# A change to a kernel

A Trainium2 kernel in raw Bass. Each change is traced through the code before it is run; then its result is given, and at the end why.

## The inputs

From the reference program:

~~~python
kernel_name = 'mk_prb_d1_jaxref_r2_d10c29'
_drawn_inputs = setup_inputs
def setup_inputs(seed: int=0):
    np.random.seed(seed)
    _w = jnp.asarray
    def _L0_attn_setup():
        import jax, jax.numpy as jnp
        import numpy as np
        B, S, D, H = (4, 1024, 512, 16)
        HD = D // H
        key = jax.random.key(seed)
        ks = jax.random.split(key, 5)
        s = 1.0 / np.sqrt(D)
        return {'x': jax.random.normal(ks[0], (B, S, D), dtype=jnp.float32), 'W_attn': jax.random.normal(ks[1], (D, 3 * D), dtype=jnp.float32) * s, 'b_attn': jnp.zeros((3 * D,), dtype=jnp.float32), 'W_proj': jax.random.normal(ks[2], (D, D), dtype=jnp.float32) * s, 'b_proj': jnp.zeros((D,), dtype=jnp.float32)}
    _L0_attn_in = _L0_attn_setup()
    def _L0_ffn_setup():
        import jax, jax.numpy as jnp
        import numpy as np
        BLOCK = 16
        _GRID = jnp.array([0.0, 0.5, 1.0, 1.5, 2.0, 3.0, 4.0, 6.0], dtype=jnp.float32)
        _MID = jnp.array([0.25, 0.75, 1.25, 1.75, 2.5, 3.5, 5.0], dtype=jnp.float32)
        def fp4_quant_dequant(x):
            shape = x.shape
            xb = x.reshape(shape[:-1] + (shape[-1] // BLOCK, BLOCK))
            scale = jnp.max(jnp.abs(xb), axis=-1, keepdims=True) / 6.0
            scale = jnp.maximum(scale, jnp.float32(1e-12))
            xn = xb / scale
            idx = jnp.searchsorted(_MID, jnp.abs(xn))
            q = _GRID[idx] * jnp.sign(xn) * scale
            return q.reshape(shape)
        def fp4_linear(x, w):
            xq = fp4_quant_dequant(x)
            wq = fp4_quant_dequant(w)
            return jnp.einsum('bsk,nk->bsn', xq, wq)
        key = jax.random.key(seed)
        k1, k2, k3, k4 = jax.random.split(key, 4)
        H, I = (512, 1408)
        x = jax.random.normal(k1, (4, 2048, H), dtype=jnp.float32)
        w_gate = jax.random.normal(k2, (I, H), dtype=jnp.float32) * 0.02
        w_up = jax.random.normal(k3, (I, H), dtype=jnp.float32) * 0.02
        w_down = jax.random.normal(k4, (H, I), dtype=jnp.float32) * 0.02
        return {'x': x, 'w_gate': w_gate, 'w_up': w_up, 'w_down': w_down}
    _L0_ffn_in = _L0_ffn_setup()
    _d = {'L0_attn_x': _L0_attn_in['x'], 'L0_attn_W_attn': _L0_attn_in['W_attn'], 'L0_attn_b_attn': _L0_attn_in['b_attn'], 'L0_attn_W_proj': _L0_attn_in['W_proj'], 'L0_attn_b_proj': _L0_attn_in['b_proj'], 'L0_ffn_w_gate': _L0_ffn_in['w_gate'], 'L0_ffn_w_up': _L0_ffn_in['w_up'], 'L0_ffn_w_down': _L0_ffn_in['w_down']}
    _x0 = _d['L0_attn_x']
    _d['L0_attn_x'] = jax.random.normal(jax.random.fold_in(jax.random.key(seed), 1), (8, 1024, 512), dtype=_x0.dtype)
    del _x0
    return _d
def setup_inputs(seed=0):
    import zlib
    import numpy as np
    out = dict(_drawn_inputs(seed))
    spreads = {'L0_attn_b_attn': (0.0, 0.1), 'L0_attn_b_proj': (0.0, 0.1)}
    factors = {}
    for name, (base, spread) in spreads.items():
        noise = np.random.default_rng([zlib.crc32(name.encode()), seed]).standard_normal(out[name].shape)
        drawn = base * np.exp(spread * noise) if base else spread * noise
        out[name] = jnp.asarray(drawn.astype(out[name].dtype))
    for name, factor in factors.items():
        out[name] = (out[name] * factor).astype(out[name].dtype)
    return out
~~~

## The kernel

This version passes the check below. Parts that the changes do not touch are left out, as marked.

~~~python
from contextlib import ExitStack
import concourse.bass as bass
from concourse import mybir
P = 128
ALU = mybir.AluOpType
ACT = mybir.ActivationFunctionType
AX = mybir.AxisListType
F32 = mybir.dt.float32
F32R = mybir.dt.float32r
BF16 = mybir.dt.bfloat16
HEADS = 16
EPS = 1e-5
MASKED = -1e30
BLK = 16
ROUND = float(2 ** 22)
# ... lines 16 to 20 left out
    def after(self, name, shape, dt=F32):
# ... lines 22 to 31 left out
def attention(nc, ctx, banks, memory, shared, x, w_attn, b_attn, w_proj, b_proj, w_gate, w_up, w_down, qk_scratch, ones_scratch,
              inv_scratch, acc, wq):
    B, S, D = x.shape
    HD = D // HEADS
    KC = D // P
# ... lines 37 to 40 left out
    HP = 2 * HD
    QC = 512
# ... lines 43 to 45 left out
    SCALE = float(HD) ** -0.5
    KS = 3 * HD
    KM = KS + 2
# ... lines 49 to 52 left out
    ST_RING, SLOTS, XR = 3, 4, 4
    RINGED = 5
# ... lines 55 to 66 left out
    TILES = 2 * ST
    TILE = [(h, q) for h in range(2) for t in range(ST // 2) for q in (ST // 2 + t, ST // 2 - 1 - t)]
    SHARE = [2, 3, 3, 2, 2, 2, 2, 0]
    M_UNIT = 2
    EARLY = TILES - sum(SHARE[:M_UNIT + 1])
    DEN_UNIT = 1
    Y_UNIT = ST - 1
    def beside(p, u):
        first = TILES + EARLY + p * TILES + sum(SHARE[:u])
        return [divmod(n, TILES) for n in range(first, first + SHARE[u]) if n < PAIRS * TILES]
    AHEAD = 2 * NQ
    QK = [(g, r, c) for c in range(NQ) for g in range(AHEAD // 2) for r in range(2)]
    QK += [(g, r, c) for g in range(AHEAD // 2, G) for r in range(2) for c in range(NQ)]
    GROUP0 = max(i for i, (g, _, _) in enumerate(QK) if g == 0) + 1
# ... lines 81 to 85 left out
    DN = {use: i for i, use in enumerate(DENSE)}
# ... lines 87 to 89 left out
    F = w_gate.shape[0]
    FC = F // P
# ... lines 92 to 97 left out
    NB = D // BLK
    sb = memory.after
    def sem(name):
        return ctx.enter_context(nc.semaphore(name))
# ... lines 102 to 122 left out
    ident = sb("ident", [P, P])
# ... lines 124 to 127 left out
    shared.xsc = sb("xsc", [P, 3, D // BLK])
    ps_s = banks.enter_context(nc.psum_tensor("ps_s", [P, S], F32))
    ps_st = banks.enter_context(nc.psum_tensor("ps_st", [P, ST_RING, 512], F32))
    ps_y = banks.enter_context(nc.psum_tensor("ps_y", [P, QC], F32))
    ps_dense = banks.enter_context(nc.psum_tensor("ps_dense", [P, 2, 512], F32))
# ... lines 133 to 199 left out
    def v_head(t, p, h):
        first = (2 * p + h) * HD
        return v[:, t, first:first + HD]
# ... lines 203 to 206 left out
    def exps(kt):
        cols = (ST - kt) * P
        a = pt[:, PT0[kt]:PT0[kt] + 2 * cols] if kt < RINGED else tail[:, TAIL0[kt]:TAIL0[kt] + 2 * cols]
# ... lines 210 to 214 left out
    def y_rows(h, s):
        first = (h + 2 * s) * HD
        return slice(first, first + HD)
    def y_cols(kt, s):
        return slice(parity_tiles(kt, s) // 2 * P, QC)
# ... lines 220 to 230 left out
    LINKS = 5
    def turn(b, i):
        return b * PER_BATCH + i
    def unit_of(b, rest, i):
        if rest is None:
            return LEFT[i]
        matrix, first = rest
        return [(GATE, b), (DOWN, b), (UP, b), (matrix, b + first)][i]
# ... lines 239 to 252 left out
    FIRST = {half: n for n, half in enumerate(HALVES)}
    NEEDS = {("QK", i): (c + 1) * PER for i, (_, _, c) in enumerate(QK)}
# ... lines 255 to 259 left out
    def batches_and_rest(eng, body):
        for first, end, matrix, unit in REST:
            with eng.Fori(first, end) as b:
                body(b, False, (matrix, unit - first))
        body(B - 1, True, None)
    def sync(sp):
# ... lines 266 to 286 left out
        def body(b, final, rest):
# ... lines 288 to 303 left out
            def stack_loads(p):
                g, o = p * 2 // HG, p * 2 % HG * HD
                loads = [(stack(p)[j * HD:(j + 1) * HD, 2 * r:2 * r + 2],
                          qk_scratch[r, part, g, o:o + HP].rearrange("(h d) n -> d h n", h=2))
                         for r, parts in ((0, (0, 1, 0)), (1, (0, 0, 1))) for j, part in enumerate(parts)]
# ... lines 309 to 321 left out
            for i, (g, r, c) in enumerate(QK):
# ... lines 323 to 363 left out
            for p in range(PAIRS):
# ... lines 365 to 370 left out
                if p == PAIRS - 3:
                    if final:
                        shared.load_first(sp)
# ... lines 374 to 384 left out
    def gpsimd(pool):
        pool.memset(ident[:, :], 0.0)
# ... lines 387 to 393 left out
        for m in (ident, identb):
# ... lines 395 to 400 left out
        def inv_std(b, t, n=1):
            pool.wait_ge(bn_tile, ONE + b * ST + t + n)
            var = mv[:, t:t + n, 1]
            nc.gpsimd.tensor_tensor(var, var, eps[:, :].to_broadcast([P, n]), ALU.add).then_inc(var_eps, n)
# ... lines 405 to 407 left out
        def body(b, final):
            for t in range(XR, ST):
                inv_std(b, t)
            def x_and_bias(t):
                pool.wait_ge(res_in[t % 2], ONE + b * (ST // 2) * DMA + (t // 2 + 1) * DMA)
                nc.gpsimd.tensor_tensor(res[:, t % 2], res[:, t % 2], bp[:, :], ALU.add).then_inc(o_res, 1)
            def sum_up(p, kt):
# ... lines 415 to 418 left out
                cols = slice(kt * P, S)
# ... lines 420 to 422 left out
                elif kt == 1:
                    nc.gpsimd.tensor_tensor(both[:, :, cols], exps(0)[:, :, cols], exps(1), ALU.add).then_inc(summed_up, 1)
                else:
                    nc.gpsimd.tensor_tensor(both[:, :, cols], both[:, :, cols], exps(kt), ALU.add).then_inc(summed_up, 1)
# ... lines 427 to 439 left out
    def vector(dve):
# ... lines 441 to 445 left out
        for k in range(KC):
            nc.vector.tensor_scalar(yt[:, k, 0:P], ident[:, :], 0.0, bvc[:, k:k + 1], ALU.mult, ALU.add).then_inc(bias_cols, 1)
# ... lines 448 to 459 left out
        def low_of_x(b, t):
            dve.wait_ge(t_hi, ONE + b * ST + t + 1)
            cols = slice(t * P, (t + 1) * P)
            nc.vector.tensor_tensor(arena[:, 1, :, cols], x_bank(t).rearrange("p (k n) -> p k n", k=KC),
                                    arena[:, 0, :, cols].bitcast(F32), ALU.subtract).then_inc(t_lo, 1)
# ... lines 465 to 469 left out
        nc.vector.tensor_tensor(bp[:, :], ps_y[:, :], bp[:, :], ALU.add).then_inc(bias_sum, 1)
        for t in range(XR):
            low_of_x(0, t)
        def body(b, final):
# ... lines 474 to 499 left out
            def divide(p):
# ... lines 501 to 505 left out
                first = p % 2 * HP
                for s in range(2):
                    rows = slice(s * HP, (s + 1) * HP)
                    nc.vector.tensor_tensor(by_tile(yt[first:first + HP, p // 2])[:, s::2], by_tile(y_bank(p)[rows]),
                                            by_tile(ob[rows, 0]), ALU.mult).then_inc(y_div, 1)
            def add(k):
                if k >= 2:
                    dve.wait_ge(o_out[k % 2], ONE + b * (ST // 2) * DMA + (k // 2) * DMA)
                elif k == 0:
                    dve.wait_ge(y_div, ONE + b * PAIRS * 2 + PAIRS * 2)
                dve.wait_ge(o_res, ONE + b * ST + k + 1)
                filled(dve, b, "P", k)
                nc.vector.tensor_tensor(ob[:, k % 2], bank("P", k), res[:, k % 2], ALU.add).then_inc(o_sum, 1)
            def low_of_qk(i):
                g, r, c = QK[i]
                dve.wait_ge(qk_hi, ONE + b * NQK + i + 1)
                nc.vector.scalar_tensor_tensor(out=stage[:, i % 2, 1].bitcast(F32R), in0=bank("QK", i),
                                               scalar=bqk[:, r * G + g:r * G + g + 1],
                                               in1=stage[:, i % 2, 0], op0=ALU.add,
# ... lines 525 to 528 left out
            def link(n, step, ins):
                ins.then_inc(q_chain, 1)
                dve.wait_ge(q_chain, ONE + n * LINKS + step)
            def wide(a):
                return a.unsqueeze(2).to_broadcast([P, NB, BLK])
            def in_blocks(a):
                return a.rearrange("p (n k) -> p n k", k=BLK)
# ... lines 536 to 544 left out
            def round_unit(i):
# ... lines 546 to 548 left out
                link(n, 5, nc.vector.scalar_tensor_tensor(out=d, in0=a, scalar=1.5 * ROUND, in1=t, op0=ALU.max, op1=ALU.add))
                nc.vector.scalar_tensor_tensor(out=d, in0=a, scalar=1.5 * ROUND, in1=d, op0=ALU.max,
# ... lines 551 to 562 left out
            aside = {("QK", 0): [(stats, b, 4)], ("QK", 1): [(norm, b, 4), (stats, b, 5)],
                     ("QK", 2): [(norm, b, 5), (stats, b, 6)], ("QK", 3): [(norm, b, 6), (stats, b, 7)],
                     ("V", 0): [(norm, b, 7), (keep,)]}
            for use in PROJ:
# ... lines 567 to 572 left out
                for step, *args in aside.get(use, []):
# ... lines 574 to 597 left out
            for p in range(PAIRS):
                for u in range(ST):
# ... lines 600 to 612 left out
                    if p == PAIRS - 1 and u == M_UNIT:
                        if final:
                            shared.quantise_first(dve)
# ... lines 616 to 626 left out
            else:
                shared.low_of_first(dve)
            one, two = beside_projection(final)
            for k in range(ST):
                add(k)
# ... lines 632 to 644 left out
    def scalar(act):
# ... lines 646 to 656 left out
        def body(b, final, rest):
            def magnitudes(i):
                n = turn(b, i)
                act.wait_ge(q_t, ONE + n + 1)
                nc.scalar.activation(unit_space[i % 2][:, 2], unit_space[i % 2][:, 1], ACT.Abs, scale=ROUND).then_inc(q_abs, 1)
# ... lines 662 to 700 left out
            for p in range(PAIRS):
                if final:
                    shared.load_gate_up(act, p)
                for kt in range(ST):
                    if final and p == PAIRS - 1 and kt == RINGED:
                        shared.abs_first(act)
# ... lines 707 to 709 left out
                    elif kt < RINGED and p:
                        last = RINGED - 1 if kt == 1 else kt
                        act.wait_ge(pv_done, ONE + b * PAIRS * ST + (p - 1) * ST + last + 1)
                        act.wait_ge(summed_up, ONE + b * SUMS + (p - 1) * RINGED + FREED[last])
# ... lines 714 to 719 left out
                    for i, (h, q, n) in enumerate(PARTS[kt]):
                        w = p * NPARTS + PART0[kt] + i
                        act.wait_ge(st_full, ONE + b * PAIRS * NPARTS + w + 1)
                        nc.scalar.activation(exps(kt)[:, h, q - kt * P:q - kt * P + n], ps_st[:, w % ST_RING, 0:n], ACT.Exp,
                                             scale=SCALE).then_inc(st_exp, 1)
# ... lines 725 to 730 left out
            else:
                for half in range(2):
                    act.dma_start(shared.wd[:, half, 0:DOWN_READY].bitcast(F32),
                                  wq[half, :, 2 * FC:2 * FC + DOWN_READY]).then_inc(wd_in, DMA)
                shared.high_of_first(act)
            one, two = beside_projection(final)
            for k, t in enumerate(OUT):
# ... lines 738 to 753 left out
    def tensor(pe):
# ... lines 755 to 757 left out
        for k in range(KC):
            pe.wait_ge(bias_cols, k + 1)
            last = nc.tensor.matmul(ps_y[:, :], yt[:, k, 0:P], wp[:, k, :], start=k == 0, stop=k == KC - 1)
        last.then_inc(bias_full, 1)
        def transpose_x(b, t):
            pe.wait_ge(t_lo, ONE + b * ST + max(t - ST_RING + 1, 0))
            pe.wait_ge(normed, ONE + b * ST + t + 1)
            for k in range(KC):
                last = nc.tensor.transpose(x_bank(t)[:, k * P:(k + 1) * P], xs[:, t % XR, k * P:(k + 1) * P],
                                           ident[:, :])
            last.then_inc(t_full, 1)
        for t in range(XR):
            transpose_x(0, t)
        def body(b, final):
# ... lines 772 to 779 left out
            def split_product(use, left, right):
                terms = [(k, lh, rh) for k in range(KC) for lh, rh in ((0, 0), (0, 1), (1, 0))]
                for n, (k, lh, rh) in enumerate(terms):
# ... lines 783 to 785 left out
                    last = nc.tensor.matmul(bank(*use), left(lh, k), right(rh, k), start=n == 0, stop=n == len(terms) - 1)
                last.then_inc(d_full, 1)
# ... lines 788 to 812 left out
            def maxima(p):
                pe.wait_ge(s_max, ONE + b * PAIRS * TILES + (p + 1) * TILES)
                nc.tensor.transpose(maxima_bank(p), mx[:, :], ident[:, :]).then_inc(m_full, 1)
            def transpose_unit(i):
# ... lines 817 to 819 left out
                for k in range(KC):
                    last = nc.tensor.transpose(ps_y[:, k * P:(k + 1) * P], unit_space[i % 2][:, 1, k * P:(k + 1) * P],
                                               ident[:, :])
                last.then_inc(q_full, 1)
            def transposed_scores(p, kt, i):
# ... lines 825 to 828 left out
                last = nc.tensor.matmul(ps_st[:, w % ST_RING, 0:n], stack(p)[0:KM, 2 + h, kt * P:(kt + 1) * P],
                                        stack(p)[0:KM, h, q:q + n], start=True, stop=not diagonal)
                if not diagonal:
                    last.then_inc(st_full, 1)
# ... lines 833 to 836 left out
            def times_v(p, kt):
# ... lines 838 to 840 left out
                for s in range(2):
                    if parity_tiles(kt, s) >= ST:
                        continue
                    for h in range(2):
                        last = nc.tensor.matmul(by_tile(y_bank(p)[y_rows(h, s), y_cols(kt, s)]), v_head(kt, p, h),
                                                exps_of_parity(kt, h, s), start=kt == 0, stop=kt == ST - 2 + s)
                last.then_inc(pv_done, 1)
            def denominators(p):
# ... lines 849 to 851 left out
                for kt in range(summed(p) - 1, ST):
                    for s in range(2):
                        if parity_tiles(kt, s) >= ST:
                            continue
                        for h in range(2):
                            if kt < summed(p):
                                src, cols = by_tile(sums(h))[:, s::2], slice(0, QC)
                            else:
                                src, cols = exps_of_parity(kt, h, s), y_cols(kt, s)
                            last = nc.tensor.matmul(by_tile(den_bank(p)[y_rows(h, s), cols]), ones[:, :], src,
                                                    start=kt < summed(p), stop=kt == ST - 2 + s)
                last.then_inc(den_full, 1)
# ... lines 864 to 925 left out
                    for n in tiles[ahead:]:
                        mask_scores(*n)
            for kt in range(RINGED, ST):
                times_v(PAIRS - 1, kt)
            denominators(PAIRS - 1)
            if not final:
                for t in range(XR - 1):
                    transpose_x(b + 1, t)
            else:
                shared.transpose_first(pe)
            def output(k, groups):
                t = OUT[k]
                for g in groups:
                    last = nc.tensor.matmul(bank("P", k), yt[:, g, t * P:(t + 1) * P], wp[:, g, :],
                                            start=g == 0, stop=g == G - 1)
                if g == G - 1:
                    last.then_inc(d_full, 1)
            pe.wait_ge(den_copy, ONE + b * NDEN + NDEN)
            for k in range(2):
                pe.wait_ge(y_div, ONE + b * PAIRS * 2 + (PAIRS - 2 + k) * 2)
                emptied("P", k)
                output(k, range(G - 1))
            if not final:
                transpose_x(b + 1, XR - 1)
            pe.wait_ge(y_div, ONE + b * PAIRS * 2 + PAIRS * 2)
            one, two = beside_projection(final)
            for k in range(ST):
                if k < 2:
                    output(k, [G - 1])
                else:
                    emptied("P", k)
                    output(k, range(G))
                if k == 3:
                    transpose_unit(one)
                if k == 5:
                    transpose_unit(two)
        batches(pe, body)
    def all_quantised(eng):
        for i in range(2):
            eng.wait_ge(q_out[i], ONE + (UNITS + 1 - i) // 2 * 2 * DMA)
    def all_added(eng):
        for i in range(2):
            eng.wait_ge(o_out[i], ONE + B * (ST // 2) * DMA)
    def projected(eng):
        eng.wait_ge(o_sum, ONE + B * ST)
    def x_read(eng):
        eng.wait_ge(t_lo, ONE + B * ST)
    shared.norm_stats, shared.ident = norm_stats, ident
    shared.wgu_in, shared.wd_in = wgu_in, wd_in
    shared.all_quantised, shared.all_added, shared.projected, shared.x_read = all_quantised, all_added, projected, x_read
    return sync, gpsimd, vector, scalar, tensor
def feed_forward(nc, ctx, memory, shared, x, F, acc, wq, out):
    N, D = x.shape
    KC, FC = D // P, F // P
    NT = N // P
    CH = [(f, min(512, F - f)) for f in range(0, F, 512)]
    TR = [(f, min(8, FC - f)) for f in range(0, FC, 8)]
    assert len(CH) == 3 and len(TR) == 2
    X_AT = FC * 3 * 2 // 3
    DMA = 16
    def sem(name):
        return ctx.enter_context(nc.semaphore(name))
    over = memory.over
    wgu = over("wgu", [P, 2, 2 * FC, D], F32R, "wa")
    wd = over("wd", [P, 2, FC, D], F32R, "arena", 2 * 2 * FC * D * 4 - 2 * KC * 3 * D * 4 - 2 * 4 * 2 * D * 4)
    xqt = over("xqt", [P, 2, KC, P], F32R, "v", 3 * D * 2 * 4)
    xt = over("xt", [P, D], F32, "xs")
    xq = over("xq", [P, D], F32, "xs", D * 4)
    xa = over("xa", [P, D], F32, "xs", 2 * D * 4)
    xd = over("xd", [P, D], F32, "xs", 3 * D * 4)
    h = over("h", [P, F], F32, "pt")
    ht = over("ht", [P, F], F32, "pt", F * 4)
    ha = over("ha", [P, F], F32, "pt", 2 * F * 4)
    hd = over("hd", [P, F], F32, "pt", 3 * F * 4)
    hs = over("hs", [P, 3, F // BLK], F32, "pt", 4 * F * 4)
    hqt = over("hqt", [P, 2, FC, P], F32R, "yt")
    at = over("at", [P, D], F32, "yt", 2 * FC * P * 4)
    ot = over("ot", [P, D], F32, "yt", 2 * FC * P * 4 + D * 4)
    silu = over("silu", [P, 3, 512], F32, "wp")
    ident, norm_stats, xsc = shared.ident, shared.norm_stats, shared.xsc
# ... lines 1006 to 1011 stand in the diff
    x_t, x_abs, x_q = sem("f_x_t"), sem("f_x_abs"), sem("f_x_q")
    h_t, h_abs, h_q = sem("f_h_t"), sem("f_h_abs"), sem("f_h_q")
    xt_full, xt_hi, xt_lo = sem("f_xt_full"), sem("f_xt_hi"), sem("f_xt_lo")
    ht_full, ht_hi, ht_lo = sem("f_ht_full"), sem("f_ht_hi"), sem("f_ht_lo")
    gu_full = sem("f_gu_full")
    s_done = sem("f_s_done")
    h_mul = sem("f_h_mul")
    o_full = sem("f_o_full")
    o_add = sem("f_o_add")
    def blocks(a):
        return a.rearrange("p (n k) -> p n k", k=BLK)
    def wide(a):
        return a.unsqueeze(2).to_broadcast([P, a.shape[1], BLK])
    LINKS = 5
    def quantise(chain, base, src, t, d, a, sc, scaled, absed, abs_value, done, free=lambda: None,
                 aside=lambda: None):
        step = [0]
        def link(ins):
            step[0] += 1
            ins.then_inc(chain, 1)
            nc.vector.wait_ge(chain, base + step[0])
        link(nc.vector.tensor_reduce(sc[:, 0], blocks(src), axis=AX.X, op=ALU.max, apply_absolute_value=True))
        link(nc.vector.tensor_scalar(sc[:, 1], sc[:, 0], 1.0 / 6.0, MIN_SCALE, ALU.mult, ALU.max))
        link(nc.vector.reciprocal(sc[:, 2], sc[:, 1]))
        link(nc.vector.tensor_scalar(sc[:, 2], sc[:, 2], TIE, None, ALU.mult))
        free()
        nc.vector.tensor_tensor(blocks(t), blocks(src), wide(sc[:, 2]), ALU.mult).then_inc(scaled, 1)
        aside()
        nc.vector.wait_ge(absed, abs_value)
        link(nc.vector.scalar_tensor_tensor(out=d, in0=a, scalar=1.5 * ROUND, in1=t, op0=ALU.max, op1=ALU.add))
        nc.vector.scalar_tensor_tensor(out=d, in0=a, scalar=1.5 * ROUND, in1=d, op0=ALU.max,
                                       op1=ALU.subtract).then_inc(done[0], 1)
# ... lines 1044 to 1049 stand in the diff
    def load_gate_up(act, p):
        half, first, units = PIECES[p]
        act.dma_start(wgu[:, half, first:first + units].bitcast(F32),
                      wq[half, :, first:first + units]).then_inc(shared.wgu_in, DMA)
    shared.load_gate_up = load_gate_up
    def sync(sp):
        def load_x(t):
            sp.dma_start(xt[:, :], x[bass.ds(t * P, P), :]).then_inc(x_in, DMA)
        def load_acc(t):
            sp.dma_start(at[:, :], acc[bass.ds(t * P, P), :]).then_inc(a_in, DMA)
        def store(t):
            sp.wait_ge(o_add, t + 1)
            sp.dma_start(out[bass.ds(t * P, P), :], ot[:, :]).then_inc(o_out, DMA)
        shared.all_quantised(sp)
        for half in range(2):
            sp.dma_start(wd[:, half, FC - 2:FC].bitcast(F32), wq[half, :, 3 * FC - 2:3 * FC]).then_inc(shared.wd_in, DMA)
        sp.wait_ge(x_t, 1)
        load_x(1)
        shared.all_added(sp)
        load_acc(0)
        for t in range(2, 4):
            sp.wait_ge(x_t, t)
            load_x(t)
        with sp.Fori(4, NT) as t:
            store(t - 4)
            load_acc(t - 3)
            sp.wait_ge(x_t, t)
            load_x(t)
        for t in range(NT - 4, NT):
            store(t)
            if t + 1 < NT:
                load_acc(t + 1)
        sp.wait_ge(o_out, NT * DMA)
    def load_first(sp):
        shared.x_read(sp)
        sp.dma_start(xt[:, :], x[0:P, :]).then_inc(x_in, DMA)
    shared.load_first = load_first
    def quantise_x(dve, t):
        dve.wait_ge(x_in, t * DMA + DMA)
        if not isinstance(t, int) or t:
            dve.wait_ge(xt_lo, t)
        nc.vector.tensor_scalar(xd[:, :], xt[:, :], norm_stats[:, bass.ds(t, 1), 0], norm_stats[:, bass.ds(t, 1), 1],
                                ALU.subtract, ALU.mult).then_inc(x_n, 1)
        dve.wait_ge(x_n, t + 1)
        quantise(x_chain, t * LINKS, xd[:, :], xq[:, :], xd[:, :], xa[:, :], xsc, x_t, x_abs, t + 1,
                 (x_d, t + 1, x_q))
    def low_of_x(dve, t):
        dve.wait_ge(xt_hi, t + 1)
        nc.vector.tensor_tensor(xqt[:, 1], ps[:, 2, 0].rearrange("p (k n) -> p k n", k=KC),
                                xqt[:, 0].bitcast(F32), ALU.subtract).then_inc(xt_lo, 1)
    def vector(dve):
        def quantise_h(t):
# ... lines 1102 to 1116 stand in the diff
            dve.wait_ge(a_in, t * DMA + DMA)
            dve.wait_ge(o_full, t + 1)
            if not isinstance(t, int) or t:
                dve.wait_ge(o_out, t * DMA)
            nc.vector.tensor_tensor(ot[:, :], ps_o[:, :], at[:, :], ALU.add).then_inc(o_add, 1)
        def step(t, first=False, second=False, last=False):
            if not first:
                quantise_h(t - 1)
            times_up(t, 0)
            times_up(t, 1)
            if not first and not second:
                add(t - 2)
            if not first:
                low_of_h(t - 1, 0)
# ... lines 1131 to 1138 stand in the diff
        step(1, second=True)
# ... lines 1140 to 1147 stand in the diff
    shared.quantise_first = lambda dve: quantise_x(dve, 0)
    shared.low_of_first = lambda dve: low_of_x(dve, 0)
    def abs_x(act, t):
        act.wait_ge(x_t, t + 1)
        nc.scalar.activation(xa[:, :], xq[:, :], ACT.Abs, scale=ROUND).then_inc(x_abs, 1)
    def high_of_x(act, t):
        act.wait_ge(xt_full, t + 1)
        nc.scalar.activation(xqt[:, 0], ps[:, 2, 0].rearrange("p (k n) -> p k n", k=KC), ACT.Copy).then_inc(xt_hi, 1)
    shared.abs_first = lambda act: abs_x(act, 0)
    shared.high_of_first = lambda act: high_of_x(act, 0)
    def scalar(act):
        def abs_h(t):
            act.wait_ge(h_t, t + 1)
            nc.scalar.activation(ha[:, :], ht[:, :], ACT.Abs, scale=ROUND).then_inc(h_abs, 1)
# ... lines 1162 to 1172 stand in the diff
                abs_h(t - 1)
            silu_of(t, 0)
            silu_of(t, 1)
            if not first:
                high_of_h(t - 1, 0)
                high_of_h(t - 1, 1)
            if not last:
                abs_x(act, t + 1)
            silu_of(t, 2)
            if not last:
                high_of_x(act, t + 1)
        step(0, first=True)
# ... lines 1185 to 1191 stand in the diff
        pe.wait_ge(x_q, t + 1)
        for k in range(KC):
            last = nc.tensor.transpose(ps[:, 2, 0, k * P:(k + 1) * P], xq[:, k * P:(k + 1) * P], ident[:, :])
        last.then_inc(xt_full, 1)
    shared.transpose_first = lambda pe: transpose_x(pe, 0)
    def tensor(pe):
# ... lines 1198 to 1238 stand in the diff
            else:
# ... lines 1240 to 1246 stand in the diff
        step(0, first=True)
        step(1, second=True)
# ... lines 1249 to 1261 stand in the diff
    groups = D // P
    with ExitStack() as ctx:
        qk_scratch = nc.dram_tensor("qk_scratch", (2, 2, groups, P, S), F32).ap()
        ones_scratch = nc.dram_tensor("ones_scratch", (2, S), F32).ap()
        inv_scratch = nc.dram_tensor("inv_scratch", (2, S), F32).ap()
        acc = nc.dram_tensor("acc_scratch", (B, S, D), F32).ap()
        wq = nc.dram_tensor("wq_scratch", (2, P, 3 * (w_gate.shape[0] // P), D), F32).ap()
        flat = "b s d -> (b s) d"
        memory, shared = Memory(nc), Shared()
        with ExitStack() as banks:
            attend = attention(nc, ctx, banks, memory, shared, x, w_attn, b_attn, w_proj, b_proj, w_gate, w_up, w_down,
                               qk_scratch, ones_scratch, inv_scratch, acc, wq)
        feed = feed_forward(nc, ctx, memory, shared, x.rearrange(flat), w_gate.shape[0], acc.rearrange(flat), wq, out.rearrange(flat))
        block = ctx.enter_context(nc.Block())
        @block.sync
        def _(sp):
            attend[0](sp)
            feed[0](sp)
        @block.gpsimd
        def _(pool):
            attend[1](pool)
        @block.vector
        def _(dve):
            attend[2](dve)
            feed[1](dve)
        @block.scalar
        def _(act):
            attend[3](act)
            feed[2](act)
        @block.tensor
        def _(pe):
            attend[4](pe)
            feed[3](pe)
_INS = ["L0_attn_x", "L0_attn_W_attn", "L0_attn_b_attn", "L0_attn_W_proj", "L0_attn_b_proj",
        "L0_ffn_w_gate", "L0_ffn_w_up", "L0_ffn_w_down"]
def kernel(**inputs):
    import numpy as _np
    import concourse.bacc as _bacc
    from concourse import mybir as _mybir
    from concourse.bass_utils import run_bass_kernel_spmd as _run
    nc = _bacc.Bacc("TRN2", target_bir_lowering=False, num_devices=1)
    arrays, args = {}, []
    for name in _INS:
        a = _np.ascontiguousarray(inputs[name])
        arrays[f"in_{name}"] = a
        args.append(nc.dram_tensor(f"in_{name}", a.shape, _mybir.dt.from_np(a.dtype), kind="ExternalInput").ap())
    shape = tuple(inputs["L0_attn_x"].shape)
    args.append(nc.dram_tensor("out_0", shape, _mybir.dt.float32, kind="ExternalOutput").ap())
    layer(nc, *args)
    r = _run(nc, [arrays], core_ids=[0])
    return r.results[0]["out_0"]
~~~

## The check

Each version is built for the chip and then run in the instruction-level simulator with its race detector on. The run must end, and the outputs must be finite and agree with the reference within bounds. A version can fail by a data race, a semaphore race, a deadlock, NaN or inf, wrong values, a read of memory that it has not written, or a refusal by the build. The simulator fills memory that was never written with NaN and refuses most reads of bytes that still belong to an earlier tile.

## Change 1, to the kernel above

~~~diff
--- before.py
+++ after.py
@@ -1006,6 +1006,8 @@
     shared.wd = wd
     ps = ctx.enter_context(nc.psum_tensor("f_ps", [P, 3, 2, 512], F32))
     ps_o = ctx.enter_context(nc.psum_tensor("f_ps_o", [P, D], F32))
+    ps_h = ctx.enter_context(nc.psum_tensor("f_ps_h", [P, 512], F32))
+    SLOT = [0, 1, 0]
     x_in, a_in, o_out = sem("f_x_in"), sem("f_a_in"), sem("f_o_out")
     x_chain, h_chain = sem("f_x_chain"), sem("f_h_chain")
     x_n = sem("f_x_n")
@@ -1044,6 +1046,8 @@
         nc.vector.wait_ge(done[0], done[1])
         nc.vector.tensor_tensor(blocks(t), blocks(d), wide(sc[:, 1]), ALU.mult).then_inc(done[2], 1)
     x_d, h_d = sem("f_x_d"), sem("f_h_d")
+    def ht_bank(n):
+        return ps[:, 2].rearrange("p a b -> p (a b)") if n == 0 else ps_h[:, :]
     PIECES = [(0, 0, 5), (0, 5, 5), (0, 10, 5), (0, 15, 7), (1, 0, 2), (1, 2, 8), (1, 10, 8), (1, 18, 4)]
     DOWN_LOADS = 4
     assert 2 * FC == 22 and FC == 11
@@ -1102,15 +1106,20 @@
             dve.wait_ge(h_mul, t * 3 + 3)
             quantise(h_chain, t * LINKS, h[:, :], ht[:, :], hd[:, :], ha[:, :], hs, h_t, h_abs, t + 1,
                      (h_d, t + 1, h_q))
+        def quantise_last_h(n, aside):
+            f, k = TR[n]
+            cols, of_scales = slice(f * P, (f + k) * P), slice(f * P // BLK, (f + k) * P // BLK)
+            quantise(h_chain, (NT - 1 + n) * LINKS, h[:, cols], ht[:, cols], hd[:, cols], ha[:, cols], hs[:, :, of_scales],
+                     h_t, h_abs, NT + n, (h_d, NT + n, h_q), aside=aside)
         def times_up(t, c):
             f, n = CH[c]
             dve.wait_ge(s_done, t * 3 + c + 1)
-            nc.vector.tensor_tensor(h[:, f:f + n], silu[:, c, 0:n], ps[:, [0, 1, 1][c], 1, 0:n],
+            nc.vector.tensor_tensor(h[:, f:f + n], silu[:, c, 0:n], ps[:, SLOT[c], 1, 0:n],
                                     ALU.mult).then_inc(h_mul, 1)
         def low_of_h(t, n):
             f, k = TR[n]
             dve.wait_ge(ht_hi, t * 2 + n + 1)
-            slot = ps[:, [2, 0][n]].rearrange("p a b -> p (a b)")[:, 0:k * P].rearrange("p (k n) -> p k n", k=k)
+            slot = ht_bank(n)[:, 0:k * P].rearrange("p (k n) -> p k n", k=k)
             nc.vector.tensor_tensor(hqt[:, 1, f:f + k], slot, hqt[:, 0, f:f + k].bitcast(F32),
                                     ALU.subtract).then_inc(ht_lo, 1)
         def add(t):
@@ -1131,8 +1140,7 @@
                 low_of_h(t - 1, 1)
             if not last:
                 quantise_x(dve, t + 1)
-            times_up(t, 2)
-            if not last:
+                times_up(t, 2)
                 low_of_x(dve, t + 1)
         shared.all_quantised(dve)
         step(0, first=True)
@@ -1140,8 +1148,9 @@
         with dve.Fori(2, NT - 1) as t:
             step(t)
         step(NT - 1, last=True)
-        quantise_h(NT - 1)
-        add(NT - 2)
+        quantise_last_h(0, lambda: times_up(NT - 1, 2))
+        dve.wait_ge(h_mul, NT * 3)
+        quantise_last_h(1, lambda: add(NT - 2))
         low_of_h(NT - 1, 0)
         low_of_h(NT - 1, 1)
         add(NT - 1)
@@ -1162,11 +1171,11 @@
         def silu_of(t, c):
             f, n = CH[c]
             act.wait_ge(gu_full, t * 3 + c + 1)
-            nc.scalar.activation(silu[:, c, 0:n], ps[:, [0, 1, 1][c], 0, 0:n], ACT.Silu).then_inc(s_done, 1)
+            nc.scalar.activation(silu[:, c, 0:n], ps[:, SLOT[c], 0, 0:n], ACT.Silu).then_inc(s_done, 1)
         def high_of_h(t, n):
             f, k = TR[n]
             act.wait_ge(ht_full, t * 2 + n + 1)
-            slot = ps[:, [2, 0][n]].rearrange("p a b -> p (a b)")[:, 0:k * P].rearrange("p (k n) -> p k n", k=k)
+            slot = ht_bank(n)[:, 0:k * P].rearrange("p (k n) -> p k n", k=k)
             nc.scalar.activation(hqt[:, 0, f:f + k], slot, ACT.Copy).then_inc(ht_hi, 1)
         def step(t, first=False, last=False):
             if not first:
@@ -1185,7 +1194,10 @@
         with act.Fori(1, NT - 1) as t:
             step(t)
         step(NT - 1, last=True)
-        abs_h(NT - 1)
+        for n, (f, k) in enumerate(TR):
+            act.wait_ge(h_t, NT + n)
+            cols = slice(f * P, (f + k) * P)
+            nc.scalar.activation(ha[:, cols], ht[:, cols], ACT.Abs, scale=ROUND).then_inc(h_abs, 1)
         high_of_h(NT - 1, 0)
         high_of_h(NT - 1, 1)
     def transpose_x(pe, t):
@@ -1198,41 +1210,41 @@
         def transpose_h(t, n):
             f, k = TR[n]
             for i in range(k):
-                last = nc.tensor.transpose(ps[:, [2, 0][n], i // 4, i % 4 * P:(i % 4 + 1) * P],
-                                           ht[:, (f + i) * P:(f + i + 1) * P], ident[:, :])
+                last = nc.tensor.transpose(ht_bank(n)[:, i * P:(i + 1) * P], ht[:, (f + i) * P:(f + i + 1) * P], ident[:, :])
             last.then_inc(ht_full, 1)
         def gate_up(t, c):
             f, n = CH[c]
             for gu in range(2):
                 terms = [(k, a, b) for k in range(KC) for a, b in ((0, 0), (0, 1), (1, 0))]
                 for i, (k, a, b) in enumerate(terms):
-                    last = nc.tensor.matmul(ps[:, [0, 1, 1][c], gu, 0:n].rearrange("p (j n) -> p j n", n=P), xqt[:, a, k],
+                    last = nc.tensor.matmul(ps[:, SLOT[c], gu, 0:n].rearrange("p (j n) -> p j n", n=P), xqt[:, a, k],
                                             wgu[:, b, gu * FC + f // P:gu * FC + (f + n) // P, k * P:(k + 1) * P],
                                             start=i == 0, stop=i == len(terms) - 1)
             last.then_inc(gu_full, 1)
-        def down(t, next_x=False):
+        def down(t, next_x=False, last_tile=False):
             terms = [(k, a, b) for k in range(FC) for a, b in ((0, 0), (0, 1), (1, 0))]
             for i, (k, a, b) in enumerate(terms):
+                if last_tile and (k, a, b) == (TR[1][0], 0, 0):
+                    pe.wait_ge(ht_lo, NT * 2)
                 if next_x and i == X_AT:
                     transpose_x(pe, t + 2)
                 last = nc.tensor.matmul(ps_o[:, :], hqt[:, a, k], wd[:, b, k], start=i == 0, stop=i == len(terms) - 1)
             last.then_inc(o_full, 1)
         def step(t, first=False, second=False, last=False):
             pe.wait_ge(xt_lo, t + 1)
-            if not first:
-                pe.wait_ge(ht_lo, t * 2 - 2)
             if first:
                 pe.wait_ge(shared.wgu_in, len(PIECES) * DMA)
+            else:
+                pe.wait_ge(h_mul, t * 3)
             gate_up(t, 0)
-            if not first:
-                pe.wait_ge(h_mul, t * 3)
             gate_up(t, 1)
+            if second:
+                shared.projected(pe)
             if not first:
                 pe.wait_ge(h_q, t)
                 transpose_h(t - 1, 0)
-                pe.wait_ge(h_mul, t * 3 + 1)
                 transpose_h(t - 1, 1)
-            pe.wait_ge(h_mul, t * 3 + 2)
+            pe.wait_ge(h_mul, t * 3 + 1)
             gate_up(t, 2)
             if first:
                 transpose_x(pe, t + 1)
@@ -1240,7 +1252,6 @@
                 pe.wait_ge(ht_lo, t * 2)
                 if second:
                     pe.wait_ge(shared.wd_in, DOWN_LOADS * DMA)
-                    shared.projected(pe)
                 else:
                     pe.wait_ge(o_add, t - 1)
                 down(t - 1, next_x=not last)
@@ -1249,13 +1260,12 @@
         with pe.Fori(2, NT - 1) as t:
             step(t)
         step(NT - 1, last=True)
-        pe.wait_ge(h_q, NT)
-        transpose_h(NT - 1, 0)
-        pe.wait_ge(h_mul, NT * 3)
-        transpose_h(NT - 1, 1)
-        pe.wait_ge(ht_lo, NT * 2)
+        for n in range(2):
+            pe.wait_ge(h_q, NT + n)
+            transpose_h(NT - 1, n)
+        pe.wait_ge(ht_lo, NT * 2 - 1)
         pe.wait_ge(o_add, NT - 1)
-        down(NT - 1)
+        down(NT - 1, last_tile=True)
     return sync, vector, scalar, tensor
 def layer(nc, x, w_attn, b_attn, w_proj, b_proj, w_gate, w_up, w_down, out):
     B, S, D = x.shape
~~~

### Trace

1. Hunks in diff order.
- Allocation: new `ps_h` [P, 512] F32 and `SLOT = [0, 1, 0]`.
- `ht_bank(n)`: n=0 is `ps[:, 2]`, n=1 is `ps_h`.
- Vector helpers: `quantise_last_h(n, aside)` is added, `times_up` uses `SLOT`, and `low_of_h` uses `ht_bank`.
- Vector `step`: `times_up(t, 2)` moves under `if not last`.
- Vector tail: two half quantisations with `times_up(NT-1, 2)` and `add(NT-2)` as asides.
- Scalar: `SLOT`, `ht_bank`, and two half `Abs` instructions at the end.
- Tensor: `transpose_h` and `gate_up` change banks, `down` gets `last_tile`, `step` waits change on `ht_lo`, `h_mul` and `projected`, and the tail splits its waits.

2. PSUM space. Attention holds `ps_s` 2 banks, `ps_st` 3, `ps_y` 1 and `ps_dense` 2, eight in all, and its `banks` stack closes before the feed-forward allocates. The new total is `ps` 6 + `ps_o` 1 + `ps_h` 1 = 8 banks, exactly the 8 of the Trainium skill's PSUM page. `ps_h` uses 3*128 = 384 fp32 columns, inside one bank. It fits.

3. Does `ps_h` collide with leftovers of attention? By allocation order `ps_dense` is banks 6 and 7, `ps_o` is 6 and `ps_h` is 7. The first write of `ps_h` is `transpose_h(0, 1)` in `step(1, second=True)`. `shared.projected(pe)` now stands before both transposes, waiting for `o_sum` at `ONE + B * ST`, after every projection `add`. The definition of `bank` is left out. If the P banks are the dense ones, that wait frees both. It also still precedes `down(0)` into `ps_o`. DVE issues those adds before entering the feed-forward, so the earlier wait makes no cycle.

4. Slots for gate/up, first tile. PE writes c=0 to banks 0,1 and c=1 to banks 2,3, waits `h_mul >= 1`, then writes c=2 to banks 0,1. `h_mul` = 1 comes from `times_up(0,0)`, which waited `s_done >= 1`, so both readers of slot 0 are finished. DVE then quantises x 1, runs `times_up(0,2)` and `low_of_x(1)`. PE's `transpose_x(1)` follows `gate_up(0,2)`. No cycle.

5. Middle tile, t=5. PE waits `xt_lo >= 6` and `h_mul >= 15`, so all three products of tile 4 have left both slots. It writes c=0 and c=1, waits `h_q >= 5`, transposes tile 4's h, waits `h_mul >= 16`, and writes c=2. Value 16 is `times_up(5,0)`. DVE issues `quantise_h(4)` and then `times_up(5,0)` without needing the later gate product. `silu[:, c]` is reused only after `h_mul >= 15`, through `gu_full`. Closed.

6. Removed `ht_lo >= t*2-2` at the head of `step`. For t=5 this is 8. Step 4 already waited `ht_lo >= t * 2` = 8 before `down(3)`. So banks 4,5 and bank 7 were read by both halves of `low_of_h(3, ...)`. Bank 4 was also used by `transpose_x(5)`, and `xt_lo >= 6` covers its last reader. The next `transpose_x(6)`, inside `down(4)`, comes after `ht_lo >= 10`. Closed.

7. Bank conflicts between ACT and DVE: `high_of_h(4,1)` reads bank 7 while `low_of_h(4,0)` may read banks 4,5. `low_of_h(4,1)` waits `ht_hi >= 10`, after ACT leaves bank 7. PE in c=2 writes banks 0,1 while c=1 is read from 2,3. All are disjoint.

8. Half quantisation counters. `TR` is (0,8), (8,3): columns 0:1024 and 1024:1408, scales 0:64 and 64:88. `h_chain` bases are (NT-1)*5 and NT*5, following 5 links for each of tiles 0..NT-2. `h_t`, `h_abs`, `h_d` and `h_q` reach NT and NT+1. ACT waits `h_t` at NT and NT+1, and PE waits `h_q` at NT and NT+1. The counts agree.

9. Is there a cycle in the tail? The aside `times_up(NT-1, 2)` waits `s_done >= 3*NT`. ACT's last `silu_of` comes before its half `Abs`, and PE's third gate product needs only `h_mul >= 3*(NT-1)+1`, already issued. The aside `add(NT-2)` waits `o_full >= NT-1`, from `down(NT-2)` in PE's last step. That needs `ht_lo >= 2*(NT-1)`, produced before either half. No cycle.

10. Final `down`. PE waits `ht_lo >= 2*NT-1` for chunks 0..7 and, at `(k, a, b) == (8, 0, 0)`, `ht_lo >= 2*NT`. That is the first term of k=8, and each low part follows its high part. `o_add >= NT-1` frees `ps_o`. Correct.

11. Who orders the h that the first half quantisation reads? The old tail called `quantise_h(NT-1)`, whose first line is `dve.wait_ge(h_mul, t * 3 + 3)`. `quantise_last_h` has no such line. The only replacement, `dve.wait_ge(h_mul, NT * 3)`, stands after the first call and before the second.
The first instruction of call 0 is `tensor_reduce(sc[:, 0], blocks(src), ...)` on `h[:, 0:1024]`. Its writers are `times_up(NT-1,0)` for 0:512 and `times_up(NT-1,1)` for 512:1024, both on DVE, signalling `h_mul` = 3*NT-2 and 3*NT-1.

12. Could an intervening wait imply those values? DVE's sequence after `times_up(NT-1,1)`:
- `add(NT-3)` waits `a_in`, `o_full >= NT-2` and `o_out`. `down(NT-3)` belongs to PE's step NT-2, so it is too early.
- `low_of_h(NT-2, 0)` and `(NT-2, 1)` wait `ht_hi` at 2*NT-3 and 2*NT-2. ACT produced these after `ht_full`, and PE issued those transposes before its wait `h_mul >= 3*(NT-1)+1`. Its waits until then prove only `h_mul >= 3*(NT-1)`.
- ACT's `silu_of(NT-1, 0/1)` waits `gu_full`, never `h_mul`.
- No DVE wait covers the signals of the add or low parts issued after the products either.
So nothing proves either product complete when the reduce starts.

13. Does queue order supply the edge? The Trainium skill's VectorE page says the DRAIN does not make a same-engine read after write safe. It also reports that one intervening DVE op removed the stale read in its measurement, and three stand here, so the values may well come out right. That is an observation about values, not a semaphore edge. The code itself is strict about such edges: `dve.wait_ge(x_n, t + 1)` before quantising xd, the links, and `quantise_h`'s own `h_mul` wait although `low_of_x` lies between. A detector requiring a happens-before edge finds a write and a read of `h[:, 0:1024]` unordered.

14. Second half: `h[:, 1024:1408]` is covered by `h_mul >= 3*NT`. That wait comes too late for the first reduce. Reuse of `ht` and `hd` is ordered by the `h_q`, `ht_full`, `ht_hi` path of tile NT-2.

15. Forecast. The bank rearrangement, counters and tail progress hold. The one fault is the missing `h_mul` wait before the first half quantisation, present on every schedule since no path supplies it. It should be reported as a data race on `h` within VectorE. The remaining doubt is whether the detector credits in-order execution across the intervening instructions.

Verdict before the run: it fails with a data race (chance of passing: 17 in 100).

### Result

The version failed with a data race.

~~~text
RaceCondition: Single-core race (core 0)
READ(h_82) without proper synchronization with prior op WRITE(h_82) which is DVE instruction #3809, but this READ is only synchronized with DVE instructions through #3808.
Prior Instruction I-3835 : DVE TensorTensor wait:S[f_s_done]>=190 out=[dt.float32@h_82_set:[[1408, 128], [1, 512]]] in=[dt.float32@silu_90_set:[[1536, 128], [1, 512]], dt.float32@f_ps_set+512:[[3072, 128], [1, 512]]] op=AluOpType.mult  update:S[f_h_mul]++1
Current Instruction I-3846 : DVE TensorReduce out=[dt.float32@hs_86_set:[[264, 128], [1, 64]]] in=[dt.float32@h_82_set:[[1408, 128], [16, 64], [1, 16]]] op=AluOpType.max axis=AxisListType.X apply_absolute_value=True  update:S[f_h_chain]++1
~~~

## Trying a fix

Step 11 found this fault: `I-3846` is the first half's `TensorReduce` on `h_82`, and `I-3835` is `times_up(63, 0)`, since `f_s_done` >= 190 is 63*3+1. A wait for both products' signals must precede that call; `h_mul` at `NT * 3 - 1`, 191, counts exactly them.

~~~diff
--- before.py
+++ after.py
@@ -1149,4 +1149,5 @@
             step(t)
         step(NT - 1, last=True)
+        dve.wait_ge(h_mul, NT * 3 - 1)
         quantise_last_h(0, lambda: times_up(NT - 1, 2))
         dve.wait_ge(h_mul, NT * 3)
~~~

The wait for 191 orders `times_up(63, 0)` and `times_up(63, 1)` before the reduce and the scaling multiply. Both are issued earlier on VectorE, so it cannot deadlock, and the third product's increment comes after the wait. The later wait for 192 still guards the second half. Banks, links and the half counters recount correctly. The remaining risk is a second race hidden in the new tail or behind left-out lines. Chance of passing: 88 in 100.

The patched version passed the check.

The run confirms that the wait for 191 closes the race and that the rest of the change passes in the simulator; the patched version was not run on a chip. The patch cures the fault with the one missing edge, and it gives up no part of the change: both asides stay where they were. Waiting for 192 at this place would deadlock, since the aside issues that product.

## Why change 1 failed

A VectorE read of what an earlier VectorE instruction wrote needs a wait or an explicit drain that covers the writer's completion. The message applies this rule, and the Trainium skill's VectorE page agrees. Before the change, `dve.wait_ge(h_mul, t * 3 + 3)` at the head of `quantise_h` supplied it for all three products. That page also measured that one intervening DVE op removes the stale read. Three stand here (`add`, two `low_of_h`), so likely only the checker objects; not run on a chip.

The trace in hindsight. The forecast was right. Steps 11 and 12 decided it and hold: the first line of `quantise_h` was lost, and no wait on another semaphore replaces it. Step 3 rests on the left-out definition of `bank` and on an assumed allocation order, as it partly says. The result settles step 15's doubt: the checker does not credit in-order execution across intervening DVE instructions. The patched version keeps the new bank plan, counters and tail, and its pass supports steps 2 to 10 in the simulator. Step 13's remark that values may come out right stays untested.

To carry over. When a helper is copied to work on part of a buffer, list the waits at the head of the original and check that some wait before each use in the copy, its own or an earlier one, covers every producer of its part, even when producer and reader share VectorE.
